# A change to a kernel

A Trainium2 kernel in raw Bass. Each change is traced through the code before it is run; then its result is given, and at the end why.

## The kernel

This version passes the check below. Parts that the changes do not touch are left out, as marked.

~~~python
from collections import namedtuple
from contextlib import ExitStack
import concourse.bass as bass
from concourse import mybir
ALU = mybir.AluOpType
ACT = mybir.ActivationFunctionType
AX = mybir.AxisListType.X
F32 = mybir.dt.float32
BF16 = mybir.dt.bfloat16
I32 = mybir.dt.int32
U32 = mybir.dt.uint32
P = 128
RUN = 8
COLS = 2 * RUN
# ... lines 15 to 17 left out
NW = 7
GCOLS = 18
HALF = 7
PERIOD = 2 * HALF + GCOLS
HOT_RING = 9
BATCH = 3
SLOTS1 = 3
NEG = -2.0 ** 100
FAR_PLACE = 2.0 ** 14
NONE = 1.0e9
# ... lines 28 to 34 stand in the diff
    NT = wq.shape[0]
    ET = we.shape[0]
    assert D == P and NT * D == 512 and ET * D == 1024
    TILES = -(-N // P)
    LAST = N - (TILES - 1) * P
# ... lines 40 to 46 left out
    CBLKS = -(-NCOLS // P)
    CFULL = E // P
    CTAIL = E - CFULL * P
    NAT = CBLKS * P
    NGR = NAT // PERIOD
    SLOTS = GCOLS * NW
# ... lines 53 to 58 left out
    ND = TILES
    RUNS = 3
# ... lines 61 to 70 left out
    with ExitStack() as ctx:
        def sb(name, shape, dt=F32):
            return ctx.enter_context(nc.sbuf_tensor(name, shape, dt))
        def sem(name):
            return ctx.enter_context(nc.semaphore(name))
        table = nc.dram_tensor("kv_table", (NPAD * ET, 2 * D), F32, kind="Internal").ap()
        table_rows = table.rearrange("(n e) c -> n (e c)", e=ET)
# ... lines 78 to 93 left out
        work = sb("work", [P, 2 * NAT + 2 * NT * D])
        ring = sb("ring", [P, 4 * COLS * 2 * D])
        stage = sb("stage", [P, 2], U32)
        identf = sb("identf", [P, P])
# ... lines 98 to 140 left out
        deg = sb("deg", [P, 2])
# ... lines 142 to 159 left out
        by_type = lambda t: t.rearrange("p (t d) -> p t d", d=D)
        ring_part = parts(ring, [0], 4 * COLS * 2 * D)
        wq_s, wk_s, wv_s = (by_type(ring_part(NT * D)) for _ in range(3))
        we_s = by_type(ring_part(ET * D))
        w0T = by_type(ring_part(2 * D))
        w0_s = ring_part(2 * D)
        x_tile = [ring_part(D) for _ in range(2)]
        acc_flat = ring_part((TILES + 1) * (D + 1))
        acc = acc_flat.rearrange("p (t c) -> p t c", c=D + 1)
        x_nat = acc_flat[:, 0:TILES * D].rearrange("p (t d) -> p t d", d=D)
        kv_rows = ring_part(ET * 2 * D).rearrange("p (e c) -> p e c", c=2 * D)
        tail_flat = ring_part(6 * D)
# ... lines 172 to 180 stand in the diff
        check_b = work[:, NAT:2 * NAT]
        nat_part = parts(picks, [0], TILES * P)
        lo_nat, key_nat, ids_nat = (nat_part(NAT) for _ in range(3))
        lo_i, key_i = lo_nat.bitcast(I32), key_nat.bitcast(I32)
# ... lines 185 to 188 left out
        hot_low = sums_part(HOT_RING * P // 2).bitcast(BF16).rearrange("p (r n) -> p r n", n=P)
        slot_rows = [sums_part(D + 1) for _ in range(2)]
# ... lines 191 to 197 stand in the diff
        kv_ring = [t.rearrange("p (j c) -> p j c", c=2 * D) for t in slot_flat]
        prob = later_part(COLS * P).rearrange("p (j w) -> p j w", w=P)
# ... lines 200 to 214 left out
        bank = [quads[i // 4][:, i % 4, :] for i in range(8)]
        far_scores = quads[1][:, 1:3, 0:P]
# ... lines 217 to 224 stand in the diff
        pads_ready = sem("pads_ready")
        setup_vec = sem("setup_vec")
# ... lines 227 to 258 left out
        xT_ps = sem("xT_ps")
        xT_copied = sem("xT_copied")
        mean_ready = sem("mean_ready")
# ... lines 262 to 270 left out
        k_ps = sem("k_ps")
        q_ps = sem("q_ps")
# ... lines 273 to 275 left out
        kT_ready = sem("kT_ready")
        low_ps = sem("low_ps")
        high_ps = sem("high_ps")
# ... lines 279 to 284 stand in the diff
        runs_ps = sem("runs_ps")
        runs_vec = sem("runs_vec")
# ... lines 287 to 348 left out
        def general_start(e):
            e.wait_ge(general_ready, 1)
            return general(e, 0, NAT), general(e, 1, GEN_PAIRS)
        def far_sweep(e, begin, body, end):
            e.wait_ge(general_ready, 1)
            tiles, runs = general(e, 2, FAR_TILES), general(e, 5, FAR_RUNS)
            with e.Fori(0, tiles) as i:
                begin(i)
                with e.Fori(0, runs) as c:
                    body(i * FAR_RUNS + c, c)
                end(i)
        CONSTS = 13
        key_j = check_a.bitcast(I32)[:, 0:KEY_W]
        PAIRS = [-(-(TILES - v) // 2) for v in range(2)]
        FILLS0 = -(-NBLK // SLOTS1)
        TABLES = 13
        KEY_BANK = (4, 5, 6, 4)
        PROB_BANK = (5, 6, 4, 5)
# ... lines 367 to 386 stand in the diff
        def load_columns(e, tile, dram, s):
            blks = tile.rearrange("p (b e) -> p b e", e=P)
# ... lines 389 to 399 left out
        def _(sp):
# ... lines 401 to 407 left out
            sp.dma_start(x_nat[0:LAST, TILES - 1, :], x[(TILES - 1) * P:N, :]).then_inc(x_part_loaded[TILES // 7 - 1], 16)
            sp.dma_start(w0_s, w0[:, :]).then_inc(L["w0"], 16)
            sp.dma_start(bias_b[:, :], b0.rearrange("(a d) -> a d", a=1).broadcast_to([P, D])).then_inc(L["weights"], 16)
# ... lines 411 to 439 left out
            def load_x(t, k, rows=P):
                sp.dma_start(x_tile[k][0:rows, :], x[bass.ds(t * P, rows), :]).then_inc(x_loaded[k], 16)
                sp.dma_start(ntype_rows[k][:, 0:rows], ntype[bass.ds(t * P, rows)].rearrange("(a n) -> a n", a=1).broadcast_to([P, rows])
                             ).then_inc(types_loaded[k], 16)
            def store(tile):
                sp.wait_ge(x1_ready, tile.t + 1)
                sp.dma_start(x1_dram[bass.ds(tile.t * P + EDGE, P), :], x1_tile[tile.k]).then_inc(x1_stored[tile.k], 16)
# ... lines 447 to 454 stand in the diff
            for t in range(TILES):
# ... lines 456 to 468 stand in the diff
            sp.sem_inc(far_stored, 16)
            def begin(i):
                gate(sp, far_tiles_done, i + 1)
                at = i * FAR_TILE + EDGE
                sp.dma_start(far_q, q_dram[:, bass.ds(at, P)]).then_inc(far_loaded, 16)
                sp.dma_start(far_x1, x1_dram[bass.ds(at, P), :]).then_inc(far_loaded, 16)
            def end(i):
                gate(sp, far_y_ready, i + 1)
                sp.dma_start(y_dram[bass.ds(y_base + i * FAR_TILE, FAR_TILE), :], far_y[0:FAR_TILE, :]).then_inc(far_stored, 16)
            def load_moves(b, k, s):
                sp.dma_start(moves[k][1:4, :], digit_dram[:, bass.ds(b * BLOCK, BLOCK)]).then_inc(s, 16)
            def load_rows(i, k, s):
                sp.dma_start(x1_rows[k], x1_dram[bass.ds(i * P, P), :]).then_inc(s, 16)
# ... lines 482 to 516 left out
            with sp.Fori(0, copies) as i:
                sp.dma_start(out[bass.ds(i * COPY, COPY), :], y_dram[bass.ds(i * COPY, COPY), :]).then_inc(out_stored, 16)
            gate(sp, out_stored, copies * 16)
        @block.gpsimd
        def _(pool):
            blk_ = slice((CBLKS - 1) * P, NAT)
# ... lines 523 to 526 left out
            pool.iota(col_i[:, :], pattern=[[P, CBLKS]], base=0, channel_multiplier=1).then_inc(consts_ready, 1)
            pool.iota(part_i[:, :], pattern=[[0, 1]], base=0, channel_multiplier=1).then_inc(consts_ready, 1)
            pool.iota(small_i[:, :], pattern=[[1, 2 * P]], base=0, channel_multiplier=0).then_inc(consts_ready, 1)
            pool.iota(tile_i[:, :], pattern=[[1, NGR]], base=0, channel_multiplier=0).then_inc(consts_ready, 1)
            pool.memset(identf[:, :], 0.0).then_inc(pool_step, 1)
            pool.wait_ge(pool_step, 1)
            pool.affine_select(out=identf[:, :], in_=identf[:, :], compare_op=ALU.not_equal, fill=1.0, base=0,
                               pattern=[[-1, P]], channel_multiplier=1).then_inc(consts_ready, 1)
            pool.memset(onesf[:, :], 1.0).then_inc(consts_ready, 1)
            pool.memset(eps_col[:, :], LN_EPS).then_inc(consts_ready, 1)
            pool.memset(zeros[:, :], 0.0).then_inc(consts_ready, 1)
            pool.memset(x_parts[:, :, D:D + 1], 1.0).then_inc(consts_ready, 1)
            pool.memset(x_parts[:, :, TW - 1:TW], 0.0).then_inc(consts_ready, 1)
            pool.iota(key_j[:, :], pattern=[[1, KEY_W]], base=-MID, channel_multiplier=0).then_inc(consts_ready, 1)
            pool.memset(gen_rows[:, D:D + 1], 1.0).then_inc(consts_ready, 1)
            pool.iota(int_t[:, 1, 0:SLOTS], pattern=[[1, GCOLS], [0, NW]], base=2 * HALF, channel_multiplier=0).then_inc(consts_ready, 1)
            pool.dma_start(mu_b[:, :], mu.rearrange("(a d) -> a d", a=1).broadcast_to([P, ET])).then_inc(L["small"], 16)
            for c in range(TILES // 7):
                ts = slice(7 * c, 7 * c + 7)
                for r, at in enumerate((0, D + 1)):
                    pool.wait_ge(*((x_high, c + 1) if r == 0 else (x_low, 2 * c + 1)))
# ... lines 548 to 551 left out
            with pool.Fori(0, cols) as c:
                gate(pool, gen_done, c + 1)
                pool.tensor_copy(stage[:, 0:1].bitcast(I32), src_n[:, bass.ds(c, 1)]).then_inc(gen_staged, 1)
                gate(pool, gen_staged, c + 1)
                pool.indirect_dma_start(gen_rows[:, 0:D], None, x, bass.IndirectOffsetOnAxis(ap=stage[:, 0:1], axis=0)
                                        ).then_inc(gen_loaded, 16)
            def weights():
                pool.wait_ge(L["small"], 16)
                pool.wait_ge(L["weights"], 80)
                for e in range(ET):
                    pool.tensor_scalar(we_s[:, e, :], we_s[:, e, :], mu_b[:, e:e + 1], SCALE, ALU.mult, ALU.mult
                                       ).then_inc(weights_ready, 1)
            def edge_keys():
                pool.wait_ge(L["etype"], 48)
                pool.tensor_scalar(spare_n[:, :], src_n[:, :], float(ET), None, ALU.mult).then_inc(pool_step, 1)
# ... lines 567 to 604 left out
        def _(pe):
# ... lines 606 to 612 left out
            def tables():
                for n, nat in ((1, lo_nat), (0, key_nat)):
                    pe.wait_ge(nat_ready, 2 - n)
                    for b in range(CBLKS):
                        at = b % 4 * P
                        tr = pe.transpose(bank[4 * n + b // 4][:, at:at + P], nat[:, b * P:(b + 1) * P], identf[:, :])
                pe.wait_ge(nat_ready, 3)
                pe.matmul(bank[3][0:SLOTS, 2 * P:2 * P + NGR], of_slot[:, :],
# ... lines 621 to 627 left out
            def slot_sum(i, h):
                if h == 0:
                    pe.wait_ge(picked_ready, i * GCOLS + (GCOLS + 2))
                    pe.wait_ge(slots_vec, i * 3 + 3)
                mm = pe.matmul(bank[2 + i % 2][0:SLOTS, 0:3 * D + 1], picked[:, i % 2, h, 0:SLOTS], x_parts[:, h, 0:3 * D + 1],
                               start=(h == 0), stop=(h == TILES - 1))
                if h == TILES - 1:
                    mm.then_inc(slots_ps, 1)
            def node_sum(i):
                pe.wait_ge(slots_vec, i * 3 + 9)
                pe.wait_ge(acc_added, added(i) if i > 0 else 1)
                if i >= 3:
                    pe.wait_ge(kw_high, i - 1)
                for o in range(2):
                    mm = pe.matmul(bank[7][:, o * (D + 1):(o + 1) * (D + 1)], slot_hot[i % 2][0:SLOTS, o * P:(o + 1) * P],
                                   slot_rows[i % 2][0:SLOTS, :], start=True, stop=True)
                mm.then_inc(nodes_ps, 1)
            def run_sum(i, h):
                k = 2 * i + h
                pe.wait_ge(run_rows[k % RUNS], (k // RUNS + 1) * (16 * HALF))
                pe.wait_ge(belongs_ready, k + 1)
                if h == 0 and i == 0:
                    gate(pe, gen_done, cols + 1)
                elif h == 0:
                    pe.wait_ge(runs_vec, 3 * i)
                for j in range(HALF):
                    mm = pe.matmul(bank[4][:, 0:3 * D + 1], belongs[h][:, j, :], near[k % RUNS][:, j, 0:3 * D + 1],
# ... lines 655 to 668 stand in the diff
                pe.transpose(front(tile)[:, P:2 * P], mean_s, identf[:, :]).then_inc(meanT_ps, 1)
            def first_product(tile):
                pe.wait_ge(meanT_copied, tile.t + 1)
                if tile.t == 0:
                    pe.wait_ge(w0_ready, 1)
                at = front(tile)[:, 2 * P:3 * P]
                pe.matmul(at, xT, w0T[:, 0, :], start=True, stop=False)
                pe.matmul(at, meanT, w0T[:, 1, :], start=False, stop=True).then_inc(h_ps, 1)
            def transpose_typed(tile):
                pe.wait_ge(x1_ready, tile.t + 1)
                pe.wait_ge(kw_low, tile.t + 1)
                pe.transpose(bank[6][:, 0:P], x1_tile[tile.k], identf[:, :]).then_inc(x1T_ps, 1)
            def project_keys(tile, sums):
                pe.wait_ge(acc_added, sums)
                pe.wait_ge(typedT_ready, tile.t + 1)
                pe.wait_ge(kw_high, tile.t + 1)
                for t in range(NT):
                    mm = pe.matmul(bank[7][:, 0:P], wk_s[:, t, :], x1_typedT[:, t, :], start=(t == 0), stop=(t == NT - 1))
                mm.then_inc(k_ps, 1)
            def project_values(tile):
                for t in range(NT):
                    pe.matmul(bank[5][:, 0:P], x1_typedT[:, t, :], wv_s[:, t, :], start=(t == 0), stop=(t == NT - 1))
            def project_queries(tile):
                for t in range(NT):
                    mm = pe.matmul(bank[5][:, P:2 * P], wq_s[:, t, :], x1_typedT[:, t, :], start=(t == 0), stop=(t == NT - 1))
                mm.then_inc(q_ps, 1)
            def low_keys(tile):
                pe.wait_ge(weights_ready, ET)
                pe.wait_ge(kT_ready, tile.t + 1)
                pe.matmul(bank[6], kT, we_s[:, 0:4, :], start=True, stop=True).then_inc(low_ps, 1)
            def high_keys(tile):
                pe.matmul(bank[7], kT, we_s[:, 4:8, :], start=True, stop=True).then_inc(high_ps, 1)
            PICK_AT = [-(-c * TILES // GCOLS) for c in range(GCOLS)]
            RUN_AT = (2, 23)
            def l0(i, late, early):
                for h in range(TILES):
# ... lines 705 to 710 left out
                    if late:
                        if h == 9:
                            transpose_typed(late)
                        if h == 16:
                            project_keys(late, added(i))
                        if h == 18:
                            project_values(late)
                        if h == 21:
                            project_queries(late)
                        if h == 27:
                            low_keys(late)
                        if h == 30:
                            high_keys(late)
                    if h == RUN_AT[1]:
                        run_sum(i, 1)
                    if early:
                        if h == 30:
                            transpose_x(early)
                        if h == 36:
                            transpose_mean(early)
# ... lines 731 to 752 stand in the diff
            pe.wait_ge(L["w0"], 16)
            for k in range(2):
                tr = pe.transpose(bank[6][:, k * P:(k + 1) * P], w0_s[:, k * D:(k + 1) * D], identf[:, :])
# ... lines 756 to 758 left out
            with pe.Fori(0, cols) as c:
                gate(pe, gen_loaded, c * 16 + 16)
                with pe.Fori(0, pairs) as t:
                    gate(pe, gen_hot_ready, c * GEN_PAIRS + t + 1)
                    for o in range(2):
                        mm = pe.matmul(bank[4][:, o * (D + 1):(o + 1) * (D + 1)], gen_hot[:, o * P:(o + 1) * P],
                                       gen_rows[:, :], start=True, stop=True)
# ... lines 766 to 777 stand in the diff
            for b in range(CBLKS):
                tr = pe.transpose(bank[b // 4][:, b % 4 * P:b % 4 * P + P], key_f[:, b * P:(b + 1) * P], identf[:, :])
# ... lines 780 to 787 left out
            def score(k):
                for g in range(4):
                    pe.wait_ge(keysT_ready, k.b * 4 + g + 1)
                    mm = pe.matmul(bank[g], queries[:, :], keysT[:, g, :], start=False, stop=True, skip_group_check=True)
                mm.then_inc(score_ps, 1)
            def transpose_keys(k):
                for g in range(4):
                    if g % 2 == 0:
                        rows_of = min(RUN, NCOLS - k.b * COLS - g // 2 * RUN)
                        pe.wait_ge(l1_rows[2 * k.u + g // 2], (k.fill * RUN + rows_of) * 16)
# ... lines 798 to 816 left out
            def values(k):
                pe.wait_ge(prob_copied, k.b * 4 + (4 + 8))
                pe.wait_ge(state_ready, k.b + 1)
                for j in range(COLS):
                    mm = pe.matmul(bank[7][:, 0:D], prob[:, j, :], kv_ring[k.u][:, j, D:2 * D],
# ... lines 822 to 827 left out
            def far(it, c):
# ... lines 829 to 837 left out
                for j in range(2):
                    mm = pe.matmul(bank[5 + j][:, 0:P], far_q, far_kT[:, j * P:(j + 1) * P], start=False, stop=True,
# ... lines 840 to 846 left out
                for j in range(2):
                    mm = pe.matmul(bank[7][:, 0:D], far_probT[:, j, :], far_rows[:, j, D:2 * D], start=(j == 0), stop=(j == 1))
# ... lines 849 to 854 left out
            for n in range(-1, NBLK + 1):
                old, new, older = blk(n), blk(n + 1), blk(n - 1)
# ... lines 857 to 869 left out
        def _(act):
# ... lines 871 to 874 left out
            last = TILES // 7
# ... lines 876 to 889 left out
            act.sem_inc(kw_high, 1)
            def tables():
                act.wait_ge(tab_ps, 1)
                for b in range(CBLKS // 4):
# ... lines 894 to 896 left out
                    act.activation(by_period(col_ids[:, at].bitcast(I32))[:, :, 0:2 * HALF], by_period(bank[b])[:, :, 0:2 * HALF],
                                   ACT.Copy).then_inc(tab_copied, 1)
                    act.activation(col_keys[:, 1, at], bank[4 + b], ACT.Copy).then_inc(tab_copied, 1)
            def take(n, c, par):
                act.wait_ge(pick_ps, n * GCOLS + (HOT_RING + c + 1))
                act.activation(picked[:, par, :, c * NW:(c + 1) * NW],
                               bank[c % 2][:, 0:KEYS].rearrange("p (h w) -> p h w", w=NW), ACT.Copy).then_inc(picked_ready, 1)
            def copy_x(tile):
                act.wait_ge(xT_ps, tile.t + 1)
                act.activation(xT, front(tile)[:, 0:P], ACT.Copy).then_inc(xT_copied, 1)
            def copy_mean(tile):
                act.wait_ge(meanT_ps, tile.t + 1)
                act.activation(meanT, front(tile)[:, P:2 * P], ACT.Copy).then_inc(meanT_copied, 1)
            def deviation(tile):
                act.wait_ge(var_ready, tile.t + 1)
                act.activation(rstd[:, :], aggr[:, 1:2], ACT.Sqrt, bias=eps_col[:, 0:1]).then_inc(std_ready, 1)
            def copy_key(tile):
                act.wait_ge(k_ps, tile.t + 1)
# ... lines 915 to 929 stand in the diff
                        if c == 0:
                            act.wait_ge(slots_ps, i + 2)
                        take(i + 1, c, (i + 1) % 2)
                    if late and c == 5:
# ... lines 934 to 939 stand in the diff
                        copy_x(early)
                    if early and c == 13:
# ... lines 942 to 969 stand in the diff
                act.activation(key_idx[:, at].bitcast(I32), bank[q][:, 0:at.stop - at.start], ACT.Copy).then_inc(keys_ready, 1)
            def exponent(k):
# ... lines 972 to 976 left out
            def copy_keys(k):
                for g in range(4):
                    act.wait_ge(keysT_ps, k.b * 4 + g + 1)
                    act.activation(keysT[:, g, :], bank[KEY_BANK[g]], ACT.Copy).then_inc(keysT_ready, 1)
# ... lines 981 to 983 left out
            def far(it, c):
                gate(act, far_keys_ps, it + 1)
                act.activation(far_kT, bank[4][:, 0:2 * P], ACT.Copy).then_inc(far_keys_ready, 1)
# ... lines 987 to 996 left out
            for n in range(-1, NBLK + 1):
                old, new, older = blk(n), blk(n + 1), blk(n - 1)
# ... lines 999 to 1006 left out
        def _(dve):
# ... lines 1008 to 1115 left out
            def hot(n, par, q):
                dve.wait_ge(pick_ps, n * GCOLS + (q * BATCH + BATCH))
                for c in range(q * BATCH, (q + 1) * BATCH):
                    dve.tensor_scalar(hot_low[:, c % HOT_RING, :], iota_n[:, :], keys_g[:, par, 1, c:c + 1], None, ALU.is_equal)
                    ins = dve.tensor_scalar(hot_key[:, c % HOT_RING, :], iota_k[:, :], keys_g[:, par, 0, c:c + 1], None,
                                            ALU.is_equal)
                ins.then_inc(hot_ready, 1)
            def join_parts(n, par):
                y, rows = bank[2 + par], slot_rows[par]
                dve.wait_ge(slots_ps, n + 3)
                dve.tensor_copy(rows[0:SLOTS, :], y[0:SLOTS, 0:D + 1]).then_inc(slots_vec, 1)
                for p in range(1, 3):
                    dve.wait_ge(slots_vec, n * 3 + (p + 6))
                    dve.tensor_tensor(rows[0:SLOTS, 0:D], rows[0:SLOTS, 0:D], y[0:SLOTS, p * D + 1:(p + 1) * D + 1], ALU.add
                                      ).then_inc(slots_vec, 1)
            def place_slots(i):
                dve.tensor_scalar(slot_hot[i % 2][0:SLOTS, :], iota_s[0:SLOTS, :], slot_node[0:SLOTS, i:i + 1], None, ALU.is_equal)
            def add_nodes(i):
                dve.wait_ge(nodes_ps, i + 1)
                dve.wait_ge(acc_added, 3 * i + 2)
                two = acc[:, i:i + 2, :]
                dve.tensor_tensor(two, two, bank[7][:, 0:2 * (D + 1)].rearrange("p (t c) -> p t c", c=D + 1), ALU.add
                                  ).then_inc(acc_added, 1)
            def belong(i, h):
                k = 2 * i + h
                if k >= 2:
                    dve.wait_ge(runs_ps, k - 1)
                first = gathered_cols(i) + h * HALF
                dve.tensor_tensor(belongs[h], col_keys[:, 1, first:first + HALF].unsqueeze(2).broadcast_to([P, HALF, P]),
                                  iota_g[:, :].unsqueeze(1).broadcast_to([P, HALF, P]), ALU.is_equal).then_inc(belongs_ready, 1)
            def add_runs(i):
                y = bank[4]
                dve.wait_ge(runs_ps, 2 * i + 2)
                dve.wait_ge(acc_added, added(i))
                dve.tensor_copy(run_sums[:, :], y[:, 0:D + 1]).then_inc(runs_vec, 1)
                for p in range(1, 3):
                    dve.wait_ge(runs_vec, 3 * i + p)
                    dve.tensor_tensor(run_sums[:, 0:D], run_sums[:, 0:D], y[:, p * D + 1:(p + 1) * D + 1], ALU.add
                                      ).then_inc(runs_vec, 1)
                dve.wait_ge(runs_vec, 3 * i + 3)
                for t, ps in ((i, slice(0, P - EDGE)), (i - 1, slice(P - EDGE, P)))[0:2 if i else 1]:
                    dve.tensor_tensor(acc[ps, t, :], acc[ps, t, :], run_sums[ps, :], ALU.add).then_inc(acc_added, 1)
            TV = 7
            def tile_link(tile, ins, k):
                ins.then_inc(tile_vec, 1)
                dve.wait_ge(tile_vec, tile.t * TV + k)
            def mean(tile, added):
                dve.wait_ge(acc_added, added)
                node = acc[:, tile.t, :]
                dve.tensor_scalar(deg[:, 1:2], node[:, D:D + 1], 0.0, None, ALU.is_equal)
# ... lines 1166 to 1179 stand in the diff
            def normalise_x1(tile):
                dve.wait_ge(std_ready, tile.t + 1)
                tile_link(tile, dve.reciprocal(rstd[:, :], rstd[:, :]), 7)
                dve.wait_ge(x1_stored[tile.k], (tile.turn + 1) * 16)
                dve.tensor_scalar(x1_tile[tile.k], rows_f, aggr[:, 0:1], rstd[:, 0:1], ALU.subtract, ALU.mult
# ... lines 1185 to 1202 stand in the diff
                if k == 0:
                    ins = dve.tensor_scalar(spare_n[:, :], dst_n[:, :], 3, 15, ALU.arith_shift_right, ALU.bitwise_and)
                elif k == 1:
                    ins = dve.tensor_scalar(X, spare_n[:, :], -2.0, 16.0, ALU.mult, ALU.add)
                elif k == 2:
                    ins = dve.tensor_scalar(spare_n[:, :], dst_n[:, :], 7, None, ALU.bitwise_and)
                elif k == 3:
                    ins = dve.tensor_scalar(Y, spare_n[:, :], -2.0, 8.0, ALU.mult, ALU.add)
                elif k == 4:
                    ins = dve.scalar_tensor_tensor(Z, X, 0.25, X, ALU.mult, ALU.mult)
                elif k == 5:
                    ins = dve.scalar_tensor_tensor(spare_b, Y, 0.25, Y, ALU.mult, ALU.mult)
                elif k == 7:
                    ins = dve.tensor_scalar(spare_b, dst_n[:, :], 0.0, FAR_PLACE, ALU.is_lt, ALU.mult)
                else:
                    ins = dve.tensor_tensor(Z, Z, spare_b, ALU.add)
                ins.then_inc(digit_vec, 1)
# ... lines 1220 to 1259 left out
            with dve.Fori(0, cols) as c:
                dve.tensor_scalar(gen_dst[:, :], dst_n[:, bass.ds(c, 1)], away[:, 1:2], None, ALU.add).then_inc(gen_vec, 1)
                gate(dve, gen_vec, c * (GEN_PAIRS + 1) + 1)
                with dve.Fori(0, pairs) as t:
# ... lines 1264 to 1266 left out
                    two = acc[:, bass.ds(t * 2, 2), :]
                    dve.tensor_tensor(two, two, bank[4][:, 0:2 * (D + 1)].rearrange("p (t c) -> p t c", c=D + 1), ALU.add
                                      ).then_inc(gen_added, 1)
                    gate(dve, gen_added, c * GEN_PAIRS + t + 1)
                    dve.tensor_scalar(gen_dst[:, :], gen_dst[:, :], -2.0 * P, None, ALU.add).then_inc(gen_vec, 1)
# ... lines 1272 to 1291 stand in the diff
                return dve.memset(state, 0.0)
            def far_fresh():
# ... lines 1294 to 1297 left out
            dve.tensor_scalar(far_neg[:, :], identf[:, :], NEG, None, ALU.mult)
# ... lines 1299 to 1309 left out
            setup(fresh())
            dve.sem_inc(prob_copied, 8)
# ... lines 1312 to 1318 stand in the diff
                dve.wait_ge(largest_ready, k.b + 1)
                dve.wait_ge(floor_ready, k.b + 1)
                dve.scalar_tensor_tensor(negmax[:, k.par:k.par + 1], largest[:, :], -1.0, floor2[:, k.par, 0:1],
                                         ALU.mult, ALU.min).then_inc(max_ready, 1)
            def next_floor(k, reset):
                dve.wait_ge(max_ready, k.b + 1)
                dve.tensor_tensor(floor2[:, 1 - k.par, :], negmax[:, k.par:k.par + 1].broadcast_to([P, 2]),
# ... lines 1326 to 1338 left out
            def y_link(n, ins, k):
                ins.then_inc(y_vec, 1)
# ... lines 1341 to 1398 left out
            for n in range(NBLK + 1):
                old, new, older = blk(n), blk(n + 1), blk(n - 1)
# ... lines 1401 to 1422 left out
def kernel(**inputs):
# ... lines 1424 to 1429 left out
    for name in _INS:
        a = _np.ascontiguousarray(inputs[name])
        arrays[f"in_{name}_dram"] = a
        args.append(nc.dram_tensor(f"in_{name}_dram", a.shape, _mybir.dt.from_np(a.dtype), kind="ExternalInput").ap())
    args.append(nc.dram_tensor("out_0_dram", inputs["x"].shape, _mybir.dt.float32, kind="ExternalOutput").ap())
# ... lines 1435 to 1437 left out
~~~

## The check

Each version is built for the chip and then run in the instruction-level simulator with its race detector on. The run must end, and the outputs must be finite and agree with the reference within bounds. A version can fail by a data race, a semaphore race, a deadlock, NaN or inf, wrong values, a read of memory that it has not written, or a refusal by the build. The simulator fills memory that was never written with NaN and refuses most reads of bytes that still belong to an earlier tile.

## Change 1, to the kernel above

~~~diff
--- before.py
+++ after.py
@@ -28,7 +28,7 @@
 LN_EPS = 1e-5
 SUM_EPS = 1e-10
 Block = namedtuple("Block", "b par u fill")
-Tile = namedtuple("Tile", "t k turn")
+Tile = namedtuple("Tile", "t k turn x fill")
 def gnn_kernel(nc, x, src, dst, etype, ntype, w0, b0, wq, wk, wv, we, mu, out):
     N, D = x.shape
     E = src.shape[0]
@@ -172,9 +172,11 @@
         x1_tile = [tail_flat[:, k * D:(k + 1) * D] for k in range(2)]
         xT, meanT, kT, mean_s = (tail_flat[:, k * D:(k + 1) * D] for k in range(2, 6))
         rows_f = ring_part(D)
+        x_tile.append(ring_part(D))
         near_flat = ring_part(2 * HALF * TW // 2)
         near = [near_flat[:, 0:HALF * TW // 2], near_flat[:, HALF * TW // 2:], src_n[:, 0:HALF * TW // 2].bitcast(F32)]
         near = [t.bitcast(BF16).rearrange("p (j c) -> p j c", c=TW) for t in near]
+        kv_other = near_flat[:, 0:ET * 2 * D].rearrange("p (e c) -> p e c", c=2 * D)
         belongs = [t.bitcast(BF16).rearrange("p (j n) -> p j n", n=P) for t in (ring_part(HALF * P // 2), more_belongs[:, :])]
         check_a = near_flat[:, 0:NAT]
         check_f = work[:, 0:NAT]
@@ -191,7 +193,7 @@
         slot_hot = [sums_part(2 * P) for _ in range(2)]
         col_keys = work[:, 0:2 * NAT].rearrange("p (a c) -> p a c", c=NAT)
         col_ids = col_keys[:, 0, :].bitcast(U32)
-        ntype_rows = [work[:, 2 * NAT + k * P:2 * NAT + (k + 1) * P].bitcast(I32) for k in range(2)]
+        ntype_rows = [work[:, 2 * NAT + k * P:2 * NAT + (k + 1) * P].bitcast(I32) for k in range(3)]
         x1_typedT = by_type(work[:, 2 * NAT + NT * D:2 * NAT + 2 * NT * D])
         later_part = parts(sums, [0], SUMS)
         slot_flat = [ring[:, u * COLS * 2 * D:(u + 1) * COLS * 2 * D] for u in range(SLOTS1)]
@@ -217,8 +219,8 @@
         scores = quads[0][:, :, :].rearrange("p a b -> p (a b)")
         L = {n: sem("loaded_" + n) for n in ("src", "dst", "etype", "w0", "weights", "small")}
         x_part_loaded = [sem(f"x_part{c}") for c in range(TILES // 7)]
-        x_loaded = [sem(f"x_loaded{k}") for k in range(2)]
-        types_loaded = [sem(f"types_loaded{k}") for k in range(2)]
+        x_loaded = [sem(f"x_loaded{k}") for k in range(3)]
+        types_loaded = [sem(f"types_loaded{k}") for k in range(3)]
         gates_passed = sem("gates_passed")
         consts_ready = sem("consts_ready")
         pool_step = sem("pool_step")
@@ -279,6 +281,7 @@
         kw_low = sem("kw_low")
         kw_high = sem("kw_high")
         row_stored = sem("row_stored")
+        other_stored = sem("other_stored")
         parts_stored = sem("parts_stored")
         run_rows = [sem(f"run_rows{u}") for u in range(RUNS)]
         belongs_ready = sem("belongs_ready")
@@ -367,20 +370,22 @@
         DIGIT_OPS = 9
         DIGIT_STEP = 4
         def tile(t):
-            return Tile(t, t % 2, t // 2)
+            return Tile(t, t % 2, t // 2, t % 2 if t < TILES - 1 else 2, t // 2 if t < TILES - 1 else 0)
+        def kv_of(tile):
+            return kv_other if tile.t == TILES - 2 else kv_rows
         def gathered_cols(i):
             return i * PERIOD
         def dense_cols(i):
             return i * PERIOD + 2 * HALF
         def by_period(t):
             return t.rearrange("p (k r) -> p k r", r=PERIOD)
-        FRONT_BANK = {TILES - 1: 0, TILES - 2: 4}
+        FRONT_BANK = {TILES - 1: 4, TILES - 2: 1, TILES - 3: 0}
         def front(tile):
             return bank[FRONT_BANK[tile.t] if tile.t in FRONT_BANK else 5]
         def added(i):
             return 3 * i if i else 1
         def sweep(body):
-            for i in range(ND):
+            for i in range(ND - 1):
                 body(i, tile(i - 3) if i >= 3 else None, tile(i - 2) if i >= 2 else None)
         def blk(b):
             return Block(b, b % 2, b % SLOTS1, b // SLOTS1) if 0 <= b < NBLK else None
@@ -447,8 +452,8 @@
                 sp.wait_ge(kw_low, tile.t + 2)
                 sp.wait_ge(kw_high, tile.t + 2)
                 sp.wait_ge(v_spread, tile.t + 2)
-                sp.dma_start(table_rows[bass.ds(tile.t * P, P), :], kv_rows.rearrange("p e c -> p (e c)")
-                             ).then_inc(row_stored, 16)
+                sp.dma_start(table_rows[bass.ds(tile.t * P, P), :], kv_of(tile).rearrange("p e c -> p (e c)")
+                             ).then_inc(other_stored if tile.t == TILES - 2 else row_stored, 16)
                 sp.wait_ge(q_copied, tile.t + 2)
                 sp.dma_start(q_dram[:, bass.ds(tile.t * P + EDGE, P)], q_tile[:, tile.k, :]).then_inc(q_stored[tile.k], 16)
             load_x(0, 0)
@@ -456,13 +461,16 @@
                 if t == 12:
                     sp.wait_ge(digit_vec, DIGIT_OPS)
                     store_digits()
-                if t + 1 < TILES:
-                    load_x(t + 1, (t + 1) % 2, P if t + 2 < TILES else LAST)
+                if t == TILES - 6:
+                    load_x(TILES - 1, 2, LAST)
+                if t + 2 < TILES:
+                    load_x(t + 1, (t + 1) % 2)
                 store(tile(t))
             for k in range(2):
                 sp.wait_ge(x1_stored[k], 16 * PAIRS[k] + 16)
                 sp.wait_ge(q_stored[k], 16 * PAIRS[k] + 16)
-            sp.wait_ge(row_stored, 16 * TILES)
+            sp.wait_ge(row_stored, 16 * (TILES - 1))
+            sp.wait_ge(other_stored, 16)
             sp.wait_ge(pads_stored, 64)
             sp.wait_ge(digits_stored, 96)
             sp.sem_inc(l1_start, 1)
@@ -655,14 +663,14 @@
                                    start=(h == 0 and j == 0), stop=(h == 1 and j == HALF - 1))
                 mm.then_inc(runs_ps, 1)
             def transpose_x(tile):
-                pe.wait_ge(x_loaded[tile.k], (tile.turn + 1) * 16)
+                pe.wait_ge(x_loaded[tile.x], (tile.fill + 1) * 16)
                 if tile.t == TILES - 1:
+                    pe.wait_ge(runs_vec, 3 * ND)
+                elif tile.t >= TILES - 3:
                     pe.wait_ge(picked_ready, ND * GCOLS + 2)
-                elif tile.t == TILES - 2:
-                    pe.wait_ge(runs_vec, 3 * ND)
                 else:
                     pe.wait_ge(q_copied, tile.t + 1)
-                pe.transpose(front(tile)[:, 0:P], x_tile[tile.k], identf[:, :]).then_inc(xT_ps, 1)
+                pe.transpose(front(tile)[:, 0:P], x_tile[tile.x], identf[:, :]).then_inc(xT_ps, 1)
             def transpose_mean(tile):
                 pe.wait_ge(xT_copied, tile.t + 1)
                 pe.wait_ge(mean_ready, tile.t + 1)
@@ -731,22 +739,42 @@
                         if h == 42:
                             first_product(early)
                     slot_sum(i, h)
-            def finish_and_begin(old, new):
-                transpose_typed(old)
-                transpose_mean(new)
-                project_keys(old, added(ND))
-                project_values(old)
-                first_product(new)
-                project_queries(old)
-                low_keys(old)
-                high_keys(old)
-            def late_part(tile):
-                transpose_typed(tile)
-                project_keys(tile, added(ND))
-                project_values(tile)
-                project_queries(tile)
-                low_keys(tile)
-                high_keys(tile)
+            def l0_last(late, early, second):
+                i = ND - 1
+                for h in range(TILES):
+                    if h == RUN_AT[0]:
+                        run_sum(i, 0)
+                    if h == 6:
+                        node_sum(i - 1)
+                    if h == 9:
+                        transpose_typed(late)
+                    if h == 12:
+                        transpose_x(early)
+                    if h == 16:
+                        project_keys(late, added(i))
+                    if h == 18:
+                        project_values(late)
+                    if h == 20:
+                        transpose_mean(early)
+                    if h == 21:
+                        project_queries(late)
+                    if h == RUN_AT[1]:
+                        run_sum(i, 1)
+                    if h == 25:
+                        first_product(early)
+                    if h == 27:
+                        low_keys(late)
+                    if h == 30:
+                        high_keys(late)
+                    if h == 33:
+                        transpose_x(second)
+                    if h == 42:
+                        transpose_mean(second)
+                    if h == 45:
+                        transpose_typed(early)
+                    if h == 47:
+                        first_product(second)
+                    slot_sum(i, h)
             tables()
             cols, pairs = general_start(pe)
             pe.wait_ge(tab_copied, TABLES)
@@ -766,12 +794,29 @@
                     mm.then_inc(gen_ps, 1)
             pe.wait_ge(x_low, 2 * (TILES // 7))
             sweep(l0)
-            transpose_x(tile(TILES - 2))
+            third, second, last = (tile(TILES - n) for n in (3, 2, 1))
+            l0_last(tile(TILES - 4), third, second)
+            project_keys(third, added(ND) - 1)
             node_sum(ND - 1)
-            finish_and_begin(tile(TILES - 3), tile(TILES - 2))
-            transpose_x(tile(TILES - 1))
-            finish_and_begin(tile(TILES - 2), tile(TILES - 1))
-            late_part(tile(TILES - 1))
+            transpose_x(last)
+            project_values(third)
+            project_queries(third)
+            low_keys(third)
+            transpose_mean(last)
+            high_keys(third)
+            first_product(last)
+            transpose_typed(second)
+            project_keys(second, added(ND))
+            project_values(second)
+            project_queries(second)
+            low_keys(second)
+            high_keys(second)
+            transpose_typed(last)
+            project_keys(last, added(ND))
+            project_values(last)
+            low_keys(last)
+            high_keys(last)
+            project_queries(last)
             pe.wait_ge(keys_nat, 1)
             pe.wait_ge(picked_ready, ND * GCOLS + 2)
             pe.wait_ge(slots_vec, ND * 3 + 6)
@@ -915,15 +960,19 @@
                 act.activation(kT, bank[7][:, 0:P], ACT.Copy).then_inc(kT_ready, 1)
             def copy_projected(tile):
                 act.wait_ge(q_ps, tile.t + 1)
-                if tile.t > 0:
-                    act.wait_ge(row_stored, tile.t * 16)
-                act.activation(kv_rows[:, :, D:2 * D], bank[5][:, 0:P].unsqueeze(1).broadcast_to([P, ET, D]), ACT.Copy
+                if tile.t == TILES - 2:
+                    act.wait_ge(runs_ps, 2 * ND)
+                elif tile.t > 0:
+                    act.wait_ge(row_stored, min(tile.t, TILES - 2) * 16)
+                act.activation(kv_of(tile)[:, :, D:2 * D], bank[5][:, 0:P].unsqueeze(1).broadcast_to([P, ET, D]), ACT.Copy
                                ).then_inc(v_spread, 1)
+            def copy_queries(tile):
+                act.wait_ge(q_ps, tile.t + 1)
                 act.wait_ge(q_stored[tile.k], (tile.turn + 1) * 16)
                 act.activation(q_tile[:, tile.k, :], bank[5][:, P:2 * P], ACT.Copy).then_inc(q_copied, 1)
             def copy_high(tile):
                 act.wait_ge(high_ps, tile.t + 1)
-                act.activation(kv_rows[:, 4:8, 0:D], by_type(bank[7]), ACT.Copy).then_inc(kw_high, 1)
+                act.activation(kv_of(tile)[:, 4:8, 0:D], by_type(bank[7]), ACT.Copy).then_inc(kw_high, 1)
             def l0(i, late, early):
                 for c in range(GCOLS):
                     if i + 1 < ND:
@@ -934,6 +983,7 @@
                         copy_key(late)
                     if late and c == 7:
                         copy_projected(late)
+                        copy_queries(late)
                     if late and c == 11:
                         copy_high(late)
                     if early and c == 11:
@@ -942,28 +992,39 @@
                         copy_mean(early)
                     if early and c == 16:
                         deviation(early)
-            def late_part(tile):
-                copy_key(tile)
-                copy_projected(tile)
-                copy_high(tile)
             act.sem_inc(v_spread, 1)
-            def finish_and_begin(old, new):
-                copy_mean(new)
-                copy_key(old)
-                copy_projected(old)
-                deviation(new)
-                copy_high(old)
             tables()
             act.wait_ge(w0_ps, 1)
             act.activation(w0T[:, :, :], by_type(bank[6][:, 0:2 * P]), ACT.Copy).then_inc(w0_ready, 1)
             for c in range(GCOLS):
                 take(0, c, 0)
             sweep(l0)
-            copy_x(tile(TILES - 2))
-            finish_and_begin(tile(TILES - 3), tile(TILES - 2))
-            copy_x(tile(TILES - 1))
-            finish_and_begin(tile(TILES - 2), tile(TILES - 1))
-            late_part(tile(TILES - 1))
+            fourth, third, second, last = (tile(TILES - n) for n in (4, 3, 2, 1))
+            copy_x(third)
+            copy_key(fourth)
+            copy_mean(third)
+            copy_projected(fourth)
+            copy_queries(fourth)
+            deviation(third)
+            copy_high(fourth)
+            copy_x(second)
+            copy_mean(second)
+            deviation(second)
+            copy_key(third)
+            copy_x(last)
+            copy_projected(third)
+            copy_queries(third)
+            copy_mean(last)
+            copy_high(third)
+            deviation(last)
+            copy_key(second)
+            copy_projected(second)
+            copy_queries(second)
+            copy_high(second)
+            copy_key(last)
+            copy_projected(last)
+            copy_high(last)
+            copy_queries(last)
             for q in range(4):
                 act.wait_ge(keys_ps, q + 1)
                 at = slice(q * 512, min(NAT, (q + 1) * 512))
@@ -1166,14 +1227,14 @@
                 tile_link(tile, dve.tensor_scalar(deg[:, 0:1], node[:, D:D + 1], 1.0, None, ALU.max), 1)
                 tile_link(tile, dve.reciprocal(deg[:, 0:1], deg[:, 0:1]), 2)
                 tile_link(tile, dve.tensor_scalar(mean_s, node[:, 0:D], deg[:, 0:1], None, ALU.mult), 3)
-                dve.wait_ge(x_loaded[tile.k], (tile.turn + 1) * 16)
-                dve.scalar_tensor_tensor(mean_s, x_tile[tile.k], deg[:, 1:2], mean_s, ALU.mult, ALU.add).then_inc(mean_ready, 1)
+                dve.wait_ge(x_loaded[tile.x], (tile.fill + 1) * 16)
+                dve.scalar_tensor_tensor(mean_s, x_tile[tile.x], deg[:, 1:2], mean_s, ALU.mult, ALU.add).then_inc(mean_ready, 1)
             def relu(tile):
                 dve.wait_ge(h_ps, tile.t + 1)
                 if tile.t == 0:
                     dve.wait_ge(L["weights"], 80)
                 tile_link(tile, dve.tensor_tensor(rows_f, front(tile)[:, 2 * P:3 * P], bias_b[:, :], ALU.add), 4)
-                tile_link(tile, dve.scalar_tensor_tensor(rows_f, rows_f, 0.0, x_tile[tile.k], ALU.max, ALU.add), 5)
+                tile_link(tile, dve.scalar_tensor_tensor(rows_f, rows_f, 0.0, x_tile[tile.x], ALU.max, ALU.add), 5)
                 dve.bn_stats(stats[:, :], rows_f).then_inc(tile_vec, 1)
                 dve.wait_ge(tile_vec, tile.t * TV + 6)
                 dve.bn_aggr(aggr[:, :], stats[:, :]).then_inc(var_ready, 1)
@@ -1185,18 +1246,18 @@
                                   ).then_inc(x1_ready, 1)
             def by_types(tile):
                 dve.wait_ge(x1T_ps, tile.t + 1)
-                dve.wait_ge(types_loaded[tile.k], (tile.turn + 1) * 16)
+                dve.wait_ge(types_loaded[tile.x], (tile.fill + 1) * 16)
                 if tile.t > 0:
                     dve.wait_ge(q_ps, tile.t)
                 for t in range(NT):
-                    ins = dve.scalar_tensor_tensor(x1_typedT[:, t, :], ntype_rows[tile.k], float(t), bank[6][:, 0:P],
+                    ins = dve.scalar_tensor_tensor(x1_typedT[:, t, :], ntype_rows[tile.x], float(t), bank[6][:, 0:P],
                                                    ALU.is_equal, ALU.mult)
                 ins.then_inc(typedT_ready, 1)
             def copy_low(tile):
                 dve.wait_ge(low_ps, tile.t + 1)
-                if tile.t > 0:
-                    dve.wait_ge(row_stored, tile.t * 16)
-                dve.tensor_copy(kv_rows[:, 0:4, 0:D], by_type(bank[6])).then_inc(kw_low, 1)
+                if 0 < tile.t != TILES - 2:
+                    dve.wait_ge(row_stored, min(tile.t, TILES - 2) * 16)
+                dve.tensor_copy(kv_of(tile)[:, 0:4, 0:D], by_type(bank[6])).then_inc(kw_low, 1)
             def digit_op(k):
                 dve.wait_ge(*((digit_vec, k) if k else (keys_nat, 1)))
                 X, Y, Z = (digits[:, i, :] for i in range(3))
@@ -1272,20 +1333,30 @@
                     gate(dve, gen_vec, c * (GEN_PAIRS + 1) + t + 2)
                 dve.sem_inc(gen_done, 1)
             sweep(l0)
+            fourth, third, second, last = (tile(TILES - n) for n in (4, 3, 2, 1))
+            join_parts(ND - 2, (ND - 2) % 2)
+            add_nodes(ND - 2)
+            by_types(fourth)
+            mean(third, added(ND - 1))
+            add_runs(ND - 1)
+            place_slots(ND - 1)
+            relu(third)
+            copy_low(fourth)
+            normalise_x1(third)
+            mean(second, added(ND) - 1)
+            relu(second)
+            by_types(third)
+            normalise_x1(second)
             join_parts(ND - 1, (ND - 1) % 2)
-            before, last = tile(TILES - 2), tile(TILES - 1)
-            mean(before, added(ND) - 1)
             add_nodes(ND - 1)
-            by_types(tile(TILES - 3))
-            relu(before)
-            copy_low(tile(TILES - 3))
-            normalise_x1(before)
             mean(last, added(ND))
-            by_types(before)
+            copy_low(third)
             relu(last)
-            copy_low(before)
+            by_types(second)
             normalise_x1(last)
+            copy_low(second)
             by_types(last)
+            copy_low(last)
             def fresh():
                 dve.memset(floor2[:, 0, 0:1], NONE)
                 dve.memset(floor2[:, 0, 1:2], 2 * NONE)
@@ -1312,7 +1383,6 @@
             dve.sem_inc(state_ready, 1)
             dve.sem_inc(floor_ready, 1)
             dve.sem_inc(l1_init, 1)
-            copy_low(last)
             def maximum(k):
                 dve.wait_ge(score_ps, k.b + 1)
                 dve.reduce_max(largest[:, :], scores, AX).then_inc(largest_ready, 1)
~~~

### Trace

1. Hunks in order.
- `Tile` gains `x` and `fill`.
- A third `x_tile` is carved from `ring`. `near_flat` and `belongs[0]` move up by D, and `kv_other` aliases `near_flat`.
- `ntype_rows` goes to three, in `work`.
- `x_loaded` and `types_loaded` go to three, and `other_stored` is new.
- `tile()`, `kv_of` and `FRONT_BANK` change (last 4, second 1, third 0). `sweep` is shortened to ND-1.
- SP: the row store goes to `kv_of`, tile TILES-1 is loaded early, and the final waits are split.
- PE: `transpose_x` waits change, and `l0_last` plus a hand-written tail replace `finish_and_begin` and `late_part`.
- ACT: `copy_queries` is split out, and there is a new tail.
- DVE: `x`/`fill` indices, `copy_low`, a new tail, and `copy_low(last)` moves earlier.

2. Sizes. `h` reaches 47 and loads go in groups of 7, so TILES = ND = 49 is the fitting value. NT·D = 512 and ET·D = 1024 are asserted. Does `ring` overflow? It holds 4·16·256 = 16384 words. The parts are 1536 + 1024 + 256 + 256 + 256 + 50·129 = 6450 + 2048 + 768 + 128 + 128 new. With TW = 3D+2 = 386 (as the slices suggest), `near_flat` adds 2702 and `belongs` 448, for a total of 16000. The margin is 384 words, so it fits. `kv_other` needs 2048 of the 2702 words.

3. `kv_other` over `near[0]` and part of `near[1]`. The last run sums are k = 96 and 97, using near[0] and near[1]. ACT's first write for tile 47 follows `act.wait_ge(runs_ps, 2 * ND)` = 98. DVE's `copy_low(second)` has no row wait, but DVE passed `dve.wait_ge(runs_ps, 2 * ND)` in effect inside `add_runs(48)`, where 2·48+2 = 98. Both writers come after the readers. `sp.wait_ge(other_stored, 16)` stands before `l1_start`.

4. `row_stored` counts. Tile 46 waits 46·16, meaning tiles 0..45 are stored. Tile 47 uses the other buffer. Tile 48 waits min(48, 47)·16 = 752, meaning tiles 0..46 are stored. The final wait 16·48 matches 48 stores. These agree.

5. Front banks. Tile 46 (bank 0) and tile 47 (bank 1) wait `picked_ready` 49·18+2 = 884, after ACT's last take. `slot_sum(48, 0)` needs 48·18+20 = 884 as well, so this blocks nothing new. Tile 48 uses bank 4 after `runs_vec` 147, the last increment of `add_runs(48)`, so its readers there are done.

6. Partial load. `load_x(TILES - 1, 2, LAST)` fills only LAST rows of the new `x_tile[2]`, while `pe.transpose(front(tile)[:, 0:P], x_tile[tile.x], ...)` reads all 128. Before, buffer 0 held tile 46's rows there. Do other bytes get written? No printed line writes rows LAST..127 of the new part, and the same holds for columns LAST.. of `ntype_rows[2]`. This is a fault if LAST < 128. N is not printed, so it is conditional.

7. Bank 7 in the normal loop. `project_keys` writes `bank[7][:, 0:P]`, ACT's `copy_key` reads it, `high_keys` writes it and `copy_high` reads it and raises `kw_high`. `kw_high` starts at 1, so after tile t it is t+2. `node_sum(i)` writes columns 0..257 after `kw_high` i-1, which means tile i-3 is finished. At a middle trip, `l0(20)` calls `node_sum(19)`. The last key user before it was tile 16 (late in l0(19)), and `kw_high` 18 = 16+2. That is exactly closed.

8. Bank 7 in the new tail. `l0_last` has late = tile 45 and runs `node_sum(47)` at h = 6 with `kw_high` 46 (tile 44). That closes in the same way. Then PE issues:
`project_keys(third, added(ND) - 1)`
`node_sum(ND - 1)`
The third is tile 46. `project_keys` waits `acc_added` 146, `typedT_ready` 47 and `kw_high` 47, then writes bank 7 columns 0..127 and raises `k_ps` to 47. Next, `node_sum(48)` waits `slots_vec` 153, `acc_added` 144 and `kw_high` 47. The last was already met by tile 45. Nothing in it names tile 46, whose keys still sit in columns 0..127.

9. Can `slots_vec` 153 imply that ACT has copied those keys? It is raised by `join_parts(48)`, which waits `slots_ps` 51 (PE) and its own `slots_vec` steps. DVE's order before it is `relu(second)`, `by_types(third)`, `normalise_x1(second)`. Its latest wait on ACT is `std_ready` 48, from `deviation(second)`. In ACT's list `copy_key(third)` comes after `deviation(second)`, so that wait does not cover it. `x1_stored[1]` ≥ 384 covers the store of tile 45 only. There is no path from `kT_ready` 47 to the join.

10. Follow it. DVE's `by_types(third)` releases PE's key product. In parallel DVE normalises the second tile and joins the parts, while ACT waits `k_ps` 47 and reads `bank[7][:, 0:P]` into `kT`. PE may begin `node_sum(48)` with `start=True` over the same columns before or during that read. `low_keys(third)` waits `kT_ready`, but it stands after `node_sum`. The skill page on PSUM says a TensorE write against a ScalarE read in one bank and quadrant is a collision, with no arbitration. If the write wins, `kT` of tile 46 holds node sums. This is an unordered write after read.

11. Remaining bank 7 uses. `high_keys(third)` follows `transpose_mean(last)`, which waits `mean_ready` 49. DVE raises that after `add_nodes(48)`, so the node sums have been read. `project_keys(second, 147)` waits `kw_high` 48 (tile 46). `project_keys(last)` waits 49. These hold.

12. Banks 5 and 6. `project_values(third)` needs tile 45's bank 5 read. `by_types(third)` waits only `q_ps` 46, but `project_keys(third)` waits `kw_high` 47, and in ACT's list `copy_high(fourth)` follows `copy_queries(fourth)`. For the last tile `copy_queries` comes after `copy_high`, and PE's `project_queries` comes last. But `copy_projected(last)` waits `q_ps` 49 before `copy_high`, while from ACT PE needs only `kT_ready` for `low_keys`, so no cycle forms. ACT's wait for queries is met, since PE is not blocked on `kw_high` 50.

13. Weighing. The unordered pair on bank 7 (PE `node_sum(48)` against ACT `copy_key` of tile 46) stands whatever N is and comes before tile 48 is transposed. The unwritten rows of `x_tile[2]` rank second, being conditional on LAST and met later on PE. The forecast is a race reported on PSUM bank 7.

Verdict before the run: it fails with a data race (chance of passing: 6 in 100).

### Result

The version failed with a data race.

~~~text
PsumBankConflict: PSUM bank conflict (core 0): PE WRITE(banks1) and the earlier Activation READ(banks1) both use PSUM bank 7, partitions 0-31, and nothing orders them: the earlier instruction is Activation instruction #1245 and engine PE is only synchronized with Activation instructions through #1244.
Prior Instruction I-25676 : ACT Activation wait:S[k_ps]>=47 out=[dt.float32@ring_set+12338:[[16384, 128], [1, 128]]] in=[dt.float32@banks1_set+1536:[[2048, 128], [1, 128]], 0, 1, 0] func=ActivationFunctionType.Copy  update:S[kT_ready]++1
Current Instruction I-15546 :  PE Matmult wait:S[kw_high]>=47 out=[dt.float32@banks1_set+1536:[[2048, 128], [1, 129]]] in=[dt.float32@sums_set+11582:[[12352, 126], [1, 129]], dt.float32@sums_set+11840:[[12352, 126], [1, 128]]] start_tensor_calc=True stop_tensor_calc=True tile_size=(128, 128) tile_position=(0, 0) 
~~~

## Trying a fix

Steps 8 to 10 found this fault: Activation #1245, `copy_key` of tile 46 at `k_ps` 47, reads bank 7 while `node_sum(ND - 1)` waits only `kw_high` 47. A repair can hold that matmul for `kT_ready` 47.

~~~diff
--- before.py
+++ after.py
@@ -798,4 +798,5 @@
             l0_last(tile(TILES - 4), third, second)
             project_keys(third, added(ND) - 1)
+            pe.wait_ge(kT_ready, third.t + 1)
             node_sum(ND - 1)
             transpose_x(last)
~~~

`kT_ready` reaches 47 when `copy_key(third)` has finished, so the node sums follow its read. No cycle arises: ACT first needs `var_ready` 48, which rests on `first_product(second)`, issued earlier by PE, and then `k_ps` 47. The other tail uses of banks 4 to 7 are covered by their waits. The remaining risk is step 6: unwritten rows of `x_tile[2]` if LAST is below 128, which this race may have hidden. Chance of passing: 62 in 100.

The patched version produced NaN or inf.

~~~text
NonfiniteError: banks1 has 2816 nan elements, 17.1875%
~~~

### A second try, on top of the first

The bank 7 race is gone, and the fault of step 6, which it hid, now shows. The message counts 2816 NaN elements in `banks1`, 17.1875% of 16384, which is 22 columns on 128 partitions. That fits LAST = 106: `load_x(TILES - 1, 2, LAST)` fills 106 rows of the fresh `x_tile[2]`, and `transpose_x(last)` reads all 128 into bank 4. Before the change the last tile reused a slot that an earlier full tile had filled. Columns 106 to 127 of `ntype_rows[2]` have the same gap, and `by_types(last)` reads them. A repair can fill both slots before the short load. A full load of tile TILES-2 into slot 2, waited for, restores the earlier pattern for both; the short load is then the second fill, so `fill` becomes 1.

~~~diff
--- before.py
+++ after.py
@@ -371,5 +371,5 @@
         DIGIT_STEP = 4
         def tile(t):
-            return Tile(t, t % 2, t // 2, t % 2 if t < TILES - 1 else 2, t // 2 if t < TILES - 1 else 0)
+            return Tile(t, t % 2, t // 2, t % 2 if t < TILES - 1 else 2, t // 2 if t < TILES - 1 else 1)
         def kv_of(tile):
             return kv_other if tile.t == TILES - 2 else kv_rows
@@ -463,4 +463,7 @@
                     store_digits()
                 if t == TILES - 6:
+                    load_x(TILES - 2, 2)
+                    sp.wait_ge(x_loaded[2], 16)
+                    sp.wait_ge(types_loaded[2], 16)
                     load_x(TILES - 1, 2, LAST)
                 if t + 2 < TILES:
~~~

Both slots now hold finite rows and valid types everywhere. SP waits for 16 on each semaphore before the short load, so the two writes are ordered, and the three readers wait for 32 through `fill` = 1. SP waits only for its own DMAs, so no cycle forms. What remains is a left-out use of the slot, or a later fault in the tail that the NaN hid. Chance of passing: 85 in 100.

The patched version passed the check.

The pass confirms both repairs for this input: `node_sum(48)` follows ACT's read, and the 22 columns are finite. The patched version was not run on a chip. It cures both faults: `node_sum(48)` now waits for the read in `copy_key(third)`, and the short load follows a full load that SP waits for. The second try speaks of three readers that wait for 32. A fourth, `relu(last)`, reads `x_tile[2]` with no wait of its own on the load; it follows `mean(last)` on DVE, which waits. Clearing both slots once, ordered before the short load, should also serve. The rows from 106 on stand for no node, and whether a chip's output would depend on them rests on lines left out. The `ntype_rows[2]` half was tested only together with the other.

## Why change 1 failed

The message and the Trainium skill's PSUM page give the deciding rule: two engines on one bank and quadrant need an order, and the hardware does not arbitrate. A chip could therefore raise a collision or copy wrong keys into `kT` (not run). In the kernel before the change, `node_sum(ND - 1)` came ahead of tile 46's keys, and `project_keys(old, added(ND))` waited for its result to be added.

The second fault has its own rule, from the check: memory that was never written holds NaN in the simulator. A short load into a fresh slot leaves the rest unwritten, and a transpose of the whole slot carries it into PSUM. Before the change those rows had been written by an earlier full tile in the same slot.

The trace in hindsight. Steps 8 to 10 decided the first failure. The `ring_set+12338` for `kT` in the message also confirms the sizes of step 2 that give 49 tiles.

Step 12 is false in "waits only `q_ps` 46": `by_types` for tile 46 also waits `x1T_ps` 47 and `types_loaded[0]`. The conclusion stands.

Step 2 guessed TW = 386, which is not printed. Step 6 named the second fault under the condition LAST < 128. The first run did not settle it. The second did, with NaN in 22 columns, which fits LAST = 106.

To carry over. When a hand-ordered tail swaps two producers that share a PSUM bank, recount each wait of the later one against the reader of the earlier one. A count that the previous tile already meets does not order the write after the current tile's read. When a partial tile moves to a fresh buffer, check who writes the rows that its load leaves out.
